# A change to a kernel

A Trainium2 kernel in raw Bass. Each change is traced through the code before it is run; then its result is given, and at the end why.

## The inputs

The reference program's inputs, by name, type and shape:

~~~text
L0_attn_hidden_states: float32 [2, 512, 512]
L0_attn_in_proj_w: float32 [18560, 512]
L0_attn_conv_w: float32 [10240, 1, 4]
L0_attn_conv_b: float32 [10240]
L0_attn_dt_bias: float32 [128]
L0_attn_A_log: float32 [128]
L0_attn_D: float32 [128]
L0_attn_norm_w: float32 [8192]
L0_attn_out_proj_w: float32 [512, 8192]
L0_ffn_base_W: float32 [512, 512]
L0_ffn_gate_W: float32 [28, 512]
L0_ffn_lora_A: float32 [28, 8, 512]
L0_ffn_lora_B: float32 [28, 512, 8]
~~~

## The kernel

This version passes the check below. Parts that the changes do not touch are left out, as marked.

~~~python
from contextlib import ExitStack
import concourse.bass as bass
from concourse import mybir
ALU = mybir.AluOpType
ACT = mybir.ActivationFunctionType
F32 = mybir.dt.float32
F32R = mybir.dt.float32r
BF16 = mybir.dt.bfloat16
U32 = mybir.dt.uint32
P = 128
BATCH = 2
SEQ = 512
HID = 512
HEADS = 128
HEAD_DIM = 64
GROUPS = 8
STATE = 128
D_INNER = HEADS * HEAD_DIM
GROUP_CH = D_INNER // GROUPS
EXPERTS = 28
RANK = 8
SCALING = 16 / RANK
EPS = 1e-5
KT = HID // P
CHUNKS = SEQ // P
STEPS = 2 * CHUNKS
HALF_HEADS = HEADS // GROUPS // 2
HALF_CH = HALF_HEADS * HEAD_DIM
HT = HALF_CH // P
LORA = EXPERTS * RANK
ROUTED = 256
LT = 2
LP = LORA // LT
CUM_ROWS = 3
PAR = 50 + 5 * HT
TILE_STEPS = [[("x1", 2)], [("x1", 3)], [("b", 0)], [("c", 0), ("x0", 0)],
              [("x0", 1)], [("x0", 2), ("x0", 3)], [("x1", 0)], [("x1", 1)]]
LAST_TILE_STEPS = [[("x1", 2)], [("x1", 3)], [], [], [], [], [], []]
FIRST_TILES = [("b", 0), ("c", 0), ("x0", 0), ("x0", 1), ("x0", 2), ("x0", 3), ("x1", 0), ("x1", 1)]
PAR_OF = {("x1", t): 5 * t for t in range(4)} | {("b", 0): 20, ("c", 0): 25} | {
    ("x0", t): 30 + 5 * t for t in range(4)}
PAR_D, PAR_NORM = 50, 50 + 3 * HT
TILES_G = sum(map(len, TILE_STEPS))
TILES_PRO = 1 + len(FIRST_TILES)
TILES_B = TILES_PRO + TILES_G * (GROUPS - 1) + sum(map(len, LAST_TILE_STEPS))
def ring_order(last):
    steps = LAST_TILE_STEPS if last else TILE_STEPS
    order = []
    for s in range(STEPS):
        if not (last and s == STEPS - 1):
            order.append(("gate", s))
        if s >= CHUNKS and not last:
            order.append(("bg", s))
        order += [("tile", s, i) for i in range(len(steps[s]))]
        order.append(("out", s))
    return {k: n for n, k in enumerate(order)}
RING = 3
RING_G = ring_order(False)
RING_LAST = ring_order(True)
HALF_0_TILES = FIRST_TILES.index(("x1", 0))
RING_PRO = {k: n for n, k in enumerate(
    [("dt",)] + [("tile", i) for i in range(HALF_0_TILES)] + [("bg", c) for c in range(CHUNKS)]
    + [("gate",)] + [("tile", i) for i in range(HALF_0_TILES, len(FIRST_TILES))])}
RING_EPI = {("base", c): c for c in range(RING)}
RING_B = len(RING_PRO) + len(RING_G) * (GROUPS - 1) + len(RING_LAST) + len(RING_EPI)
assert len(RING_G) % RING == 0 and TILES_G % 2 == 0
LOADS_B = 1 + 4 * GROUPS - 1 + 2
CREDIT = 2
def layer_kernel(nc, x_in, w_xbc, w_dt, w_gate, w_out, w_base, w_routed, w_lora_b, params,
                 dt_bias, a_log, ident_in, tri_in, rows_rhs_in, rows_lhs_in, expert_ids, out):
    cum_dram = nc.dram_tensor("cum_rows", [HEADS, CUM_ROWS, SEQ], BF16, kind="Internal").ap()
    with ExitStack() as ctx:
        def sb(name, shape, dt=F32):
            return ctx.enter_context(nc.sbuf_tensor(name, shape, dt))
        def ps(name, shape):
            return ctx.enter_context(nc.psum_tensor(name, shape, F32))
        def sem(name):
            return ctx.enter_context(nc.semaphore(name))
# ... lines 79 to 81 left out
        xn_hi = sb("xn_hi", [P, KT, SEQ], F32R)
        xn_lo = sb("xn_lo", [P, KT, SEQ], F32R)
        acc = sb("acc", [P, CHUNKS, HID])
        part = sb("part", [P, CHUNKS, HID])
        x_cm = sb("x_cm", [P, 2, HT, SEQ])
# ... lines 87 to 93 left out
        tile_raw = sb("tile_raw", [P, 2, KT * P])
        tile_hi = sb("tile_hi", [P, 2, KT * P], F32R)
        tile_lo = sb("tile_lo", [P, 2, KT * P], F32R)
        load_raw = sb("load_raw", [P, 4, HID])
# ... lines 98 to 115 left out
        xd = sb("xd", [P, HALF_CH])
# ... lines 117 to 136 left out
        bias = sb("bias", [HEADS, 1])
# ... lines 138 to 155 left out
        ring = ps("ring", [P, RING, 512])
        ps_diff = ps("ps_diff", [P, HALF_HEADS, P])
        ps_x = ps("ps_x", [P, 512])
        ps_y = ps("ps_y", [P, 512])
        ps_s = ps("ps_s", [P, 512])
# ... lines 161 to 165 left out
        x_loaded, cum_stored = sem("x_loaded"), sem("cum_stored")
        par_in, par_done = sem("par_in"), sem("par_done")
        tile_in = [sem("tile_in0"), sem("tile_in1")]
        tile_hi_done, tile_lo_done = sem("tile_hi_done"), sem("tile_lo_done")
        load_in = sem("load_in")
        gate_hi_done, gate_lo_done = sem("gate_hi_done"), sem("gate_lo_done")
# ... lines 172 to 174 left out
        ring_full, ring_free = sem("ring_full"), sem("ring_free")
# ... lines 176 to 189 left out
        var_done, rstd_done = sem("var_done"), sem("rstd_done")
        acc_done = sem("acc_done")
        ln_var, ln_pow, ln_out = sem("ln_var"), sem("ln_pow"), sem("ln_out")
        turned, turned_hi, turned_lo = sem("turned"), sem("turned_hi"), sem("turned_lo")
        dve_link, a_exp = sem("dve_link"), sem("a_exp")
        dt_abs, dt_exp, dt_w, dt_ln, dt_a = (sem(n) for n in ("dt_abs", "dt_exp", "dt_w", "dt_ln", "dt_a"))
        dt_turned = sem("dt_turned")
        cum_ready, cum_exps, cum_sub, cum_split = sem("cum_ready"), sem("cum_exps"), sem("cum_sub"), sem("cum_split")
        acc_zeroed = sem("acc_zeroed")
        routed_ready, base_last = sem("routed_ready"), sem("base_last")
        top_done, prob_exp, hg_done, hg_turned, hgt_done = (
            sem(n) for n in ("top_done", "prob_exp", "hg_done", "hg_turned", "hgt_done"))
        res_in, fin_done, out_stored = sem("res_in"), sem("fin_done"), sem("out_stored")
        def done(b, g, s, back=0):
            return g * STEPS + (CREDIT + b * GROUPS * STEPS + s - back + 1)
        def carried(b, g, s):
            n = 2 * (CHUNKS - 1)
            return g * n + (b * GROUPS * n + (s // CHUNKS) * (CHUNKS - 1) + s % CHUNKS + 1)
        def received(b, g, s):
            return carried(b, g, s - 1)
        def decayed(b, g, s):
            n = 2 * (CHUNKS - 2)
            return g * n + (b * GROUPS * n + (s // CHUNKS) * (CHUNKS - 2) + s % CHUNKS)
        def tile_no(b, g, s, i, last):
            steps = LAST_TILE_STEPS if last else TILE_STEPS
            return g * TILES_G + (b * TILES_B + TILES_PRO + sum(map(len, steps[:s])) + i)
        def tile_slot(b, s, i, last):
            n = tile_no(b, GROUPS - 1 if last else 0, s, i, last)
            return n % 2
        def ring_no(b, g, key, last):
            local = (RING_LAST if last else RING_G)[key]
            return g * len(RING_G) + (b * RING_B + len(RING_PRO) + local)
        def ring_slot(b, key, last):
            return ring_no(b, GROUPS - 1 if last else 0, key, last) % RING
        def first_no(b, i):
            return b * TILES_B + 1 + i
        def ring_pro(b, key):
            return b * RING_B + RING_PRO[key]
        def ring_epi(b, key):
            return (b + 1) * RING_B - len(RING_EPI) + RING_EPI[key]
        def half_no(b, g, h):
            return g * 2 + (b * 2 * GROUPS + h + 1)
        def gate_no(b, g, h):
            return g * 2 + (b * (2 * GROUPS + 2) + h + 1)
        def load_no(b, g, k):
            return g * (16 * 4) + 16 * (b * LOADS_B + 1 + k + 1)
        def par_no(b, g):
            return g + (b * (GROUPS + 1) + 2)
        def bg_no(b, g, c):
            return g * CHUNKS + (b * GROUPS * CHUNKS + c + 1)
        def gate_step(b, g, s):
            return g * STEPS + (b * GROUPS * STEPS + s + 1)
        def chunk(c):
            return slice(c * P, (c + 1) * P)
        def heads(g, s):
            return bass.ds(g * (2 * HALF_HEADS) + (s // CHUNKS) * HALF_HEADS, HALF_HEADS)
        def by_head(ap):
            return ap.rearrange("p (h d) -> p h d", h=HALF_HEADS)
        def over_dim(ap):
            return ap.unsqueeze(2).to_broadcast([P, HALF_HEADS, HEAD_DIM])
        def f(ap):
            return ap.bitcast(F32)
        def cm_of(tile):
            kind, t = tile
            return {"b": b_cm[:, :], "c": c_cm[:, :], "x0": x_cm[:, 0, t, :], "x1": x_cm[:, 1, t, :]}[kind]
        def next_tiles(s, last):
            if s == STEPS - 1:
                return [] if last else TILE_STEPS[0]
            return (LAST_TILE_STEPS if last else TILE_STEPS)[s + 1]
        def is_last(last, s):
            return last and s == STEPS - 1
        def run_groups(eng, body):
            with eng.Fori(0, GROUPS - 1) as g:
                body(g, False)
            body(GROUPS - 1, True)
        block = ctx.enter_context(nc.Block())
        @block.sync
        def _(sp):
# ... lines 268 to 274 left out
            def group_of(tile, g):
                return g if tile in (("x1", 2), ("x1", 3)) else g + 1
            def load_rows(b, g, s):
                sp.wait_ge(diff_done, done(b, g, s, 2))
                hb = g * 2 + s // CHUNKS
                rows = cum_dram[bass.ds(hb * HALF_HEADS, HALF_HEADS)]
                tokens = chunk(s % CHUNKS)
                sp.dma_start(rows_rhs[0:CUM_ROWS, s % 2, :].rearrange("a (q i) -> a q i", i=P),
                             rows.rearrange("q a t -> a q t")[:, :, tokens]).then_inc(rows_in[s % 2], 16)
                sp.dma_start(rows_lhs[CUM_ROWS:CUM_ROWS * (1 + HALF_HEADS), s % 2, :],
                             rows.rearrange("q a t -> (q a) t")[:, tokens]).then_inc(rows_in[s % 2], 16)
            def load_tile(b, tile, n, slot, group):
                kind, t = tile
                row = {"x0": t, "x1": HT + t, "b": 2 * HT, "c": 2 * HT + 1}[kind]
                src = w_xbc[group * (2 * HT + 2) + row] if isinstance(group, int) else \
                    w_xbc[bass.ds(group * (2 * HT + 2) + row, 1)].rearrange("a p n -> (a p) n")
                sp.wait_ge(tile_lo_done, n - 1)
                sp.dma_start(tile_raw[:, slot, :], src).then_inc(tile_in[slot], 16)
            def load(src, split, value):
                sp.wait_ge(split, value)
                sp.dma_start(load_raw[:, :, :].rearrange("p a n -> p (a n)"), src).then_inc(load_in, 16)
            def pick_half(w, g, h):
                if isinstance(g, int):
                    return w[2 * g + h]
                return w[bass.ds(g * 2 + h, 1)].rearrange("a p n -> (a p) n")
            for b in range(BATCH):
                sp.dma_start(par_next[:, :], params[0]).then_inc(par_in, 16)
                n = b * TILES_B
                if b:
                    sp.wait_ge(tile_lo_done, n - 1)
                sp.dma_start(tile_raw[:, n % 2, :], w_dt).then_inc(tile_in[n % 2], 16)
                for i, tile in enumerate(FIRST_TILES):
                    n = first_no(b, i)
                    if n >= 2:
                        load_tile(b, tile, n, n % 2, group_of(tile, -1))
                    else:
                        sp.dma_start(tile_raw[:, n % 2, :], w_xbc[2 * HT]).then_inc(tile_in[n % 2], 16)
                    if i == 0:
                        if b:
                            load(w_gate[0], gate_lo_done, b * (2 * GROUPS + 2))
                        else:
                            sp.dma_start(load_raw[:, :, :].rearrange("p a n -> p (a n)"), w_gate[0]).then_inc(load_in, 16)
                    if i == 2:
                        load(w_out[0], gate_lo_done, gate_no(b, 0, 0))
                        sp.wait_ge(par_done, par_no(b, -1))
                        sp.dma_start(par_next[:, :], params[1]).then_inc(par_in, 16)
                sp.wait_ge(cum_split, b + 1)
                sp.dma_start(cum_dram, cum_parts[:, :, :]).then_inc(cum_stored, 16)
# ... lines 323 to 326 left out
                def body(g, last):
                    for s in range(STEPS):
# ... lines 329 to 333 left out
                        if s == 1:
                            sp.wait_ge(wout_lo_first, half_no(b, g, 0))
                            load(pick_half(w_gate, g, 1), wout_lo_done, half_no(b, g, 0))
                            if not last:
                                sp.wait_ge(par_done, par_no(b, g))
                                sp.dma_start(par_next[:, :], params[bass.ds(g + 2, 1)].rearrange("a p n -> (a p) n")
                                             ).then_inc(par_in, 16)
# ... lines 341 to 351 left out
                run_groups(sp, body)
                sp.wait_ge(gate_lo_done, gate_no(b, GROUPS, 0))
                sp.dma_start(load_raw[:, 0:2, :].rearrange("p a n -> p (a n)"), w_routed).then_inc(load_in, 16)
                sp.wait_ge(y_turned, done(b, GROUPS - 1, STEPS - 1))
                sp.dma_start(x_cm[:, 0, :, :], x_in[b].rearrange("(c p) n -> p c n", p=P)).then_inc(res_in, 16)
                if b < BATCH - 1:
                    sp.wait_ge(acc_done, (b + 1) * GROUPS * CHUNKS)
                    sp.dma_start(part[:, :, :], x_in[b + 1].rearrange("(c p) n -> p c n", p=P)).then_inc(x_loaded, 16)
                for c in range(CHUNKS):
                    sp.wait_ge(fin_done, b * CHUNKS + c + 1)
                    sp.dma_start(out[b, chunk(c), :], x_cm[:, 0, c, :]).then_inc(out_stored, 16)
            sp.wait_ge(out_stored, 16 * BATCH * CHUNKS)
        @block.tensor
        def _(pe):
            def product(dst, pairs_lhs, pairs_rhs, group=False):
                n = len(pairs_lhs)
                for k, ((lh, ll), (rh, rl)) in enumerate(zip(pairs_lhs, pairs_rhs)):
                    nc.tensor.matmul(dst, lh, rh, start=(k == 0), stop=False)
                    nc.tensor.matmul(dst, lh, rl, start=False, stop=False)
                    last = nc.tensor.matmul(dst, ll, rh, start=False, stop=(k == n - 1 and not group))
                return last
            def ring_wait(r):
                if not isinstance(r, int) or r >= RING:
                    pe.wait_ge(ring_free, r - (RING - 1))
            def project_tile(n, slot, r, bank):
                pe.wait_ge(tile_lo_done, n + 1)
                ring_wait(r)
                last = product(ring[:, bank, :],
                               [(tile_hi[:, slot, chunk(k)], tile_lo[:, slot, chunk(k)]) for k in range(KT)],
                               [(xn_hi[:, k, :], xn_lo[:, k, :]) for k in range(KT)])
                last.then_inc(ring_full, 1)
            def gate_product(c, r, bank):
                ring_wait(r)
                product(ring[:, bank, :],
                        [(xn_hi[:, k, chunk(c)], xn_lo[:, k, chunk(c)]) for k in range(KT)],
                        [(wg_hi[:, k, :], wg_lo[:, k, :]) for k in range(KT)]).then_inc(ring_full, 1)
            def out_product(r, bank):
                ring_wait(r)
                product(ring[:, bank, :],
                        [(yt_hi[:, t, :], yt_lo[:, t, :]) for t in range(HT)],
                        [(wo_hi[:, t, :], wo_lo[:, t, :]) for t in range(HT)]).then_inc(ring_full, 1)
            def bg_product(c, r, bank):
                ring_wait(r)
                nc.tensor.transpose(ring[:, bank, 0:P], b_cm[:, chunk(c)], ident[:, :])
                nc.tensor.matmul(ring[:, bank, P:2 * P], b_cm[:, chunk(c)], c_cm[:, chunk(c)],
                                 start=True, stop=True).then_inc(ring_full, 1)
# ... lines 398 to 401 left out
            pe.sem_inc(ydiag_ready, CREDIT)
            pe.sem_inc(y_turned, CREDIT)
            def turn_normed(i, c):
                pe.wait_ge(ln_out, i + 1)
                if i >= 2:
                    pe.wait_ge(turned_lo, i - 1)
                bank = (ps_x, ps_s)[i % 2]
                for k in range(KT):
                    last = nc.tensor.transpose(bank[:, chunk(k)], x_cm[:, 1, c, chunk(k)], ident[:, :])
                last.then_inc(turned, 1)
            for b in range(BATCH):
                for c in range(CHUNKS):
                    turn_normed(2 * CHUNKS * b + c, c)
                pe.wait_ge(turned_lo, 2 * CHUNKS * b + CHUNKS)
                def first_tile(i):
                    n, r = first_no(b, i), ring_pro(b, ("tile", i))
                    project_tile(n, n % 2, r, r % RING)
                n, r = b * TILES_B, ring_pro(b, ("dt",))
                project_tile(n, n % 2, r, r % RING)
                first_tile(0)
                pe.wait_ge(ring_free, r + 1)
                for c in range(CHUNKS):
                    last = nc.tensor.transpose(ps_y[:, chunk(c)], xd[:, chunk(c)], ident[:, :])
                last.then_inc(dt_turned, 1)
                first_tile(1)
                first_tile(2)
                pe.wait_ge(dt_a, b + 1)
                a_all = y_off[:, :]
                nc.tensor.matmul(ps_x[:, :], tri[:, :], a_all, start=True, stop=True)
                nc.tensor.matmul(ps_s[:, :], ones[:, :], a_all, start=True, stop=True)
                for c in range(CHUNKS):
                    last = nc.tensor.matmul(ps_y[:, chunk(c)], a_all[:, chunk(c)], tri[:, :], start=True, stop=True)
                last.then_inc(cum_ready, 1)
                for i in range(3, HALF_0_TILES):
                    first_tile(i)
                for c in range(CHUNKS):
                    if c == 0:
                        pe.wait_ge(conv_done, first_no(b, 1) - b)
                    r = ring_pro(b, ("bg", c))
                    bg_product(c, r, r % RING)
                pe.wait_ge(gate_lo_done, gate_no(b, 0, 0))
                r = ring_pro(b, ("gate",))
                gate_product(0, r, r % RING)
# ... lines 445 to 457 left out
                def carry(g, s):
                    if s % CHUNKS > 0:
                        pe.wait_ge(st_lo_done, carried(b, g, s - 1))
                        product(ps_s[:, :], [(c_hi[:, s % CHUNKS, :], c_lo[:, s % CHUNKS, :])],
                                [(st_hi[:, :], st_lo[:, :])]).then_inc(yoff_ready, 1)
                def open_sum(g, s):
                    pe.wait_ge(dx_done, done(b, g, s))
                    pe.wait_ge(yt_lo_done, done(b, g, s, 1))
                    for t in range(HT):
                        nc.tensor.matmul(ps_y[:, chunk(t)], dx[:, t, :], ident[:, :], is_transpose=True,
                                         start=(t == 0), stop=False, skip_group_check=True)
# ... lines 469 to 532 left out
                def route(c):
                    pe.wait_ge(turned_lo, 2 * CHUNKS * b + CHUNKS + c + 1)
                    if c == 0:
                        pe.wait_ge(gate_lo_done, gate_no(b, GROUPS, 1))
                    product(routed[:, c, :], [(xn_hi[:, k, chunk(c)], xn_lo[:, k, chunk(c)]) for k in range(KT)],
                            [(wo_hi[:, k, 0:ROUTED], wo_lo[:, k, 0:ROUTED]) for k in range(KT)]
                            ).then_inc(routed_ready, 1)
# ... lines 540 to 565 left out
        def _(act):
            def hi_tile(slot, landed):
                act.wait_ge(tile_in[slot], landed)
                nc.scalar.activation(tile_hi[:, slot, :], tile_raw[:, slot, :], ACT.Copy).then_inc(tile_hi_done, 1)
            def hi_load(dst, value, tiles=range(KT), width=HID):
                act.wait_ge(load_in, value)
                for k in tiles:
                    src = load_raw[:, k, :] if width == HID else \
                        load_raw[:, 0:2, :].rearrange("p a n -> p (a n)")[:, k * width:(k + 1) * width]
                    nc.scalar.activation(dst[:, k, 0:width], src, ACT.Copy).then_inc(gate_hi_done, 1)
            def scale_wout(value, norm, tiles=range(HT)):
                act.wait_ge(load_in, value)
                for t in tiles:
                    nc.scalar.activation(load_raw[:, t, :], load_raw[:, t, :], ACT.Copy,
                                         scale=norm[:, t:t + 1]).then_inc(wout_scaled, 1)
            def hi_wout(n, q):
                act.wait_ge(wout_scaled, n * HT)
                nc.scalar.activation(wo_hi[:, 2 * q:2 * q + 2, :], load_raw[:, 2 * q:2 * q + 2, :],
                                     ACT.Copy).then_inc(wout_hi_done, 1)
            def scale_conv(tile, r, bank, buf):
                o = PAR_OF[tile]
                act.wait_ge(ring_full, r + 1)
                nc.scalar.activation(conv[:, buf, :], ring[:, bank, :], ACT.Identity,
                                     bias=par[:, o + 4:o + 5], scale=par[:, o + 3:o + 4]).then_inc(conv_scaled, 1)
            def tanh_conv(r, buf):
                act.wait_ge(ring_free, r + 1)
                nc.scalar.activation(conv_tanh[:, buf, :], conv[:, buf, :], ACT.Tanh).then_inc(conv_tanh_done, 1)
            def tanh_gate(r, bank):
                act.wait_ge(ring_full, r + 1)
                nc.scalar.activation(gate_tanh[:, :], ring[:, bank, :], ACT.Tanh, scale=0.5).then_inc(gate_tanh_done, 1)
            def hi_bg(c, r, bank):
                act.wait_ge(ring_full, r + 1)
                nc.scalar.activation(bt_hi[:, c, :], ring[:, bank, 0:P], ACT.Copy)
                nc.scalar.activation(c_hi[:, c, :], c_cm[:, chunk(c)], ACT.Copy).then_inc(bg_hi_done, 1)
            def hi_turned(i, c):
                act.wait_ge(turned, i + 1)
                nc.scalar.activation(xn_hi[:, :, chunk(c)], (ps_x, ps_s)[i % 2][:, :].rearrange("p (k t) -> p k t", k=KT),
                                     ACT.Copy).then_inc(turned_hi, 1)
            for q in (decay_done, xs_hi_done, mix_hi_done, sq_done, yt_hi_done):
                act.sem_inc(q, CREDIT)
            act.wait_ge(consts_in, 16 * 8)
            nc.scalar.activation(a_b[:, :], alog_b[:, :], ACT.Exp).then_inc(a_exp, 1)
            for b in range(BATCH):
                def first_tile(i):
                    n = first_no(b, i)
                    if i > 0:
                        act.wait_ge(ring_full, ring_pro(b, ("tile", i - 2) if i > 1 else ("dt",)) + 1)
                    elif b:
                        act.wait_ge(conv_done, n - 2 - b + (i == 0))
                    hi_tile(n % 2, 16 * (n // 2 + 1))
                def first_scale(i):
                    n = first_no(b, i)
                    r = ring_pro(b, ("tile", i))
                    if n - 2 - b > 0:
                        act.wait_ge(conv_done, n - 2 - b)
                    scale_conv(FIRST_TILES[i], r, r % RING, n % 2)
                def first_tanh(i):
                    tanh_conv(ring_pro(b, ("tile", i)), first_no(b, i) % 2)
                first_tile(-1)
                first_tile(0)
                hi_load(wg_hi, 16 * (b * LOADS_B + 1))
                for c in range(CHUNKS):
                    hi_turned(2 * CHUNKS * b + c, c)
                r = ring_pro(b, ("dt",))
                act.wait_ge(ring_full, r + 1)
                nc.scalar.activation(xd[:, :], ring[:, r % RING, :], ACT.Identity, bias=bias[:, 0:1]).then_inc(ring_free, 1)
                first_tile(1)
                act.wait_ge(dt_turned, b + 1)
                nc.scalar.activation(y_sum[:, :], ps_y[:, :], ACT.Abs).then_inc(dt_abs, 1)
                act.wait_ge(dt_abs, b + 1)
                nc.scalar.activation(y_sq[:, :], y_sum[:, :], ACT.Exp, scale=-1.0).then_inc(dt_exp, 1)
                act.wait_ge(par_done, par_no(b, -1))
                first_tile(2)
                first_scale(0)
# ... lines 640 to 664 left out
                def split_decay(g, s):
                    act.wait_ge(diff_done, done(b, g, s))
                    act.wait_ge(mix_done, done(b, g, s, 1))
                    nc.scalar.activation(decay[:, :, :], ps_diff[:, :, :], ACT.Abs).then_inc(diff_abs, 1)
                    act.wait_ge(diff_abs, gate_step(b, g, s))
                    nc.scalar.activation(decay[:, :, :], decay[:, :, :], ACT.Exp, scale=-1.0).then_inc(decay_done, 1)
                def hi_xs(g, s):
                    act.wait_ge(xs_done, done(b, g, s))
                    act.wait_ge(ydiag_ready, done(b, g, s, 1))
                    nc.scalar.activation(xs_hi[:, :], xs[:, :], ACT.Copy).then_inc(xs_hi_done, 1)
                def hi_mix(g, s):
                    act.wait_ge(mix_done, done(b, g, s))
                    nc.scalar.activation(mix_hi[:, :, :], mix[:, :, :], ACT.Copy).then_inc(mix_hi_done, 1)
                def hi_xd(g, s):
                    if s % CHUNKS < CHUNKS - 1:
                        act.wait_ge(xd_done, carried(b, g, s))
                        nc.scalar.activation(xd_hi[:, :], xd[:, :], ACT.Copy).then_inc(xd_hi_done, 1)
                def hi_next(g, s, last):
                    for i in range(len(next_tiles(s, last))):
                        slot = tile_slot(b, s + 1, i, last)
                        n0 = tile_no(b, 0, s + 1, i, last)
                        hi_tile(slot, g * (16 * TILES_G // 2) + 16 * (n0 // 2 + 1))
# ... lines 687 to 762 left out
        def _(pool):
            powers = [0]
            def power():
                powers[0] += 1
                pool.wait_ge(ln_var, powers[0])
                nc.gpsimd.tensor_tensor(ln_rstd[:, :], veps[:, :], minus_half[:, :].to_broadcast([P, CHUNKS]),
                                        ALU.pow).then_inc(ln_pow, 1)
            def lo_tile(n, slot):
                pool.wait_ge(tile_hi_done, n + 1)
                nc.gpsimd.tensor_tensor(tile_lo[:, slot, :], tile_raw[:, slot, :], f(tile_hi[:, slot, :]),
                                        ALU.subtract).then_inc(tile_lo_done, 1)
            def lo_load(dst, hi, value, width=HID):
                for k in range(KT):
                    pool.wait_ge(gate_hi_done, value * KT - (KT - 1 - k))
                    src = load_raw[:, k, :] if width == HID else \
                        load_raw[:, 0:2, :].rearrange("p a n -> p (a n)")[:, k * width:(k + 1) * width]
                    last = nc.gpsimd.tensor_tensor(dst[:, k, 0:width], src, f(hi[:, k, 0:width]), ALU.subtract)
                last.then_inc(gate_lo_done, 1)
            def make_dx(which, h, c):
                o = PAR_D + which * HT
                nc.gpsimd.tensor_tensor(dx[:, :, :], x_cm[:, h, :, chunk(c)],
                                        par[:, o:o + HT].unsqueeze(2).to_broadcast([P, HT, P]),
                                        ALU.mult).then_inc(dx_done, 1)
            pool.sem_inc(dx_done, CREDIT)
            pool.sem_inc(xs_lo_done, CREDIT)
            pool.sem_inc(y_done, CREDIT)
            nc.gpsimd.memset(minus_half[:, :], -0.5)
            nc.gpsimd.memset(ones[:, :], 1.0).then_inc(consts_done, 1)
            pool.wait_ge(consts_done, 1)
            for b in range(BATCH):
                for i in range(-1, 1):
                    lo_tile(first_no(b, i), first_no(b, i) % 2)
                power()
                nc.gpsimd.memset(acc[:, :, :], 0.0).then_inc(acc_zeroed, 1)
                lo_load(wg_lo, wg_hi, gate_no(b, 0, 0))
                for i in range(1, len(FIRST_TILES)):
                    lo_tile(first_no(b, i), first_no(b, i) % 2)
                def make_xd(g, s):
                    if s % CHUNKS < CHUNKS - 1:
                        pool.wait_ge(xs_done, done(b, g, s))
                        nc.gpsimd.tensor_tensor(by_head(xd[:, :]), by_head(xs[:, :]),
                                                over_dim(end_dec[:, s % CHUNKS, heads(g, s)]),
                                                ALU.mult).then_inc(xd_done, 1)
                def lo_xs(g, s):
                    pool.wait_ge(xs_hi_done, done(b, g, s))
                    nc.gpsimd.tensor_tensor(xs_lo[:, :], xs[:, :], xs_hi[:, :], ALU.subtract).then_inc(xs_lo_done, 1)
                def lo_xd(g, s):
                    if s % CHUNKS < CHUNKS - 1:
                        pool.wait_ge(xd_hi_done, carried(b, g, s))
                        nc.gpsimd.tensor_tensor(xd_lo[:, :], xd[:, :], f(xd_hi[:, :]),
                                                ALU.subtract).then_inc(xd_lo_done, 1)
                pool.wait_ge(conv_done, first_no(b, HALF_0_TILES - 1) - b)
                make_dx(0, 0, 0)
                pool.wait_ge(cum_exps, 2 * b + 2)
# ... lines 817 to 862 left out
                                                    over_dim(chunk_dec[:, c2, heads(g, s + 1)]),
                                                    ALU.mult).then_inc(state_decayed, 1)
                        for i in range(len(next_tiles(s, last)[:1])):
                            lo_tile(tile_no(b, g, s + 1, i, last), tile_slot(b, s + 1, i, last))
                run_groups(pool, body)
                lo_load(wo_lo, wo_hi, gate_no(b, GROUPS, 1), width=ROUTED)
                for _ in range(3):
                    power()
        @block.vector
        def _(dve):
            links = [0]
            def link(*instructions):
                for ins in instructions:
                    ins.then_inc(dve_link, 1)
                links[0] += len(instructions)
                dve.wait_ge(dve_link, links[0])
            norms = [0]
            def layer_norm(src, ready=None):
                made = []
                for c in range(CHUNKS):
                    if ready:
                        ready(c)
                    made.append(nc.vector.bn_stats(stats[:, c, :], src(c)))
                link(*made)
                link(*[nc.vector.bn_aggr(mv[:, c, :], stats[:, c, :]) for c in range(CHUNKS)])
                nc.vector.tensor_scalar(veps[:, :], mv[:, :, 1], EPS, None, ALU.add).then_inc(ln_var, 1)
                norms[0] += 1
                dve.wait_ge(ln_pow, norms[0])
            def normed(dst, src, c):
                return nc.vector.tensor_scalar(dst, src, mv[:, c, 0:1], ln_rstd[:, c:c + 1], ALU.subtract, ALU.mult)
            def lo_turned(i, c):
                dve.wait_ge(turned_hi, i + 1)
                nc.vector.tensor_tensor(xn_lo[:, :, chunk(c)], (ps_x, ps_s)[i % 2][:, :].rearrange("p (k t) -> p k t", k=KT),
                                        f(xn_hi[:, :, chunk(c)]), ALU.subtract).then_inc(turned_lo, 1)
            def tap_conv(tile, n, b, bank, buf):
                o = PAR_OF[tile]
                dve.wait_ge(conv_scaled, n - b)
                total = conv[:, buf, :]
                for d in (1, 2, 3):
                    if d > 1:
                        dve.wait_ge(conv_tapped, (n - b) * 2 - 2 + d - 1)
                    ins = nc.vector.scalar_tensor_tensor(
                        out=total[:, d:SEQ], in0=ring[:, bank, 0:SEQ - d], scalar=par[:, o + 3 - d:o + 4 - d],
                        in1=total[:, d:SEQ], op0=ALU.mult, op1=ALU.add)
                    ins.then_inc(ring_free if d == 3 else conv_tapped, 1)
            def make_conv(tile, n, b, buf):
                dve.wait_ge(conv_tanh_done, n - b)
                nc.vector.scalar_tensor_tensor(out=cm_of(tile), in0=conv_tanh[:, buf, :], scalar=1.0,
                                               in1=conv[:, buf, :], op0=ALU.add, op1=ALU.mult).then_inc(conv_done, 1)
            def make_gate(slot, bank, value):
                dve.wait_ge(gate_tanh_done, value)
                nc.vector.scalar_tensor_tensor(out=gate[:, slot, :], in0=gate_tanh[:, :], scalar=1.0,
                                               in1=ring[:, bank, :], op0=ALU.add, op1=ALU.mult).then_inc(ring_free, 1)
            def make_bg(c, bank, value):
                dve.wait_ge(bg_hi_done, value)
                nc.vector.tensor_tensor(bt_lo[:, c, :], ring[:, bank, 0:P], f(bt_hi[:, c, :]), ALU.subtract)
                nc.vector.tensor_tensor(gram[:, c, :], ring[:, bank, P:2 * P], tri[:, :], ALU.mult).then_inc(ring_free, 1)
                nc.vector.tensor_tensor(c_lo[:, c, :], c_cm[:, chunk(c)], f(c_hi[:, c, :]),
                                        ALU.subtract).then_inc(bg_lo_done, 1)
            def take_params(b, g):
                dve.wait_ge(par_in, g * 16 + 16 * (b * (GROUPS + 1) + 2))
                if not isinstance(g, int) or g >= 0:
                    dve.wait_ge(dx_done, done(b, g, 0))
                nc.vector.tensor_scalar(par[:, 0:PAR_D], par_next[:, 0:PAR_D], 0.5, None, ALU.mult)
                nc.vector.tensor_copy(par[:, PAR_D:PAR], par_next[:, PAR_D:PAR]).then_inc(par_done, 1)
                dve.wait_ge(par_done, par_no(b, g))
            def take_out(c, half, r, bank):
                dve.wait_ge(ring_full, r + 1)
                if half == 0:
                    nc.vector.tensor_copy(part[:, c, :], ring[:, bank, :]).then_inc(ring_free, 1)
                    return
                nc.vector.tensor_tensor(out_tmp[:, :], ring[:, bank, :], part[:, c, :], ALU.add).then_inc(ring_free, 1)
            def sum_out(c, r, normed):
                dve.wait_ge(rstd_done, normed)
                dve.wait_ge(ring_free, r + 1)
                nc.vector.scalar_tensor_tensor(out=acc[:, c, :], in0=out_tmp[:, :], scalar=rstd[:, c:c + 1],
                                               in1=acc[:, c, :], op0=ALU.mult, op1=ALU.add).then_inc(acc_done, 1)
            for q in (mix_done, mix_lo_done, xs_done, yt_lo_done):
                dve.sem_inc(q, CREDIT)
            dve.wait_ge(consts_in, 16 * 8)
            for slot in range(2):
                nc.vector.tensor_copy(rows_rhs[:, slot, :], decay[:, :, :].rearrange("p h i -> p (h i)"))
                nc.vector.tensor_copy(rows_lhs[:, slot, :], mix[:, 0, :])
            for b in range(BATCH):
                take_params(b, -1)
                dve.wait_ge(x_loaded, 16 * (b + 1))
                layer_norm(lambda c: part[:, c, :])
                for c in range(CHUNKS):
                    normed(x_cm[:, 1, c, :], part[:, c, :], c).then_inc(ln_out, 1)
                for c in range(CHUNKS):
                    lo_turned(2 * CHUNKS * b + c, c)
                def first_tap(i):
                    n, r = first_no(b, i), ring_pro(b, ("tile", i))
                    tap_conv(FIRST_TILES[i], n, b, r % RING, n % 2)
                def first_conv(i):
                    make_conv(FIRST_TILES[i], first_no(b, i), b, first_no(b, i) % 2)
                dve.wait_ge(dt_exp, b + 1)
                nc.vector.tensor_scalar(out_tmp[:, :], y_sq[:, :], 1.0, None, ALU.add).then_inc(dt_w, 1)
                first_tap(0)
                dve.wait_ge(dt_ln, b + 1)
                link(nc.vector.tensor_scalar(xs[:, :], out_tmp[:, :], -1.0, 1e-30, ALU.add, ALU.max))
                link(nc.vector.reciprocal(y_off[:, :], xs[:, :]))
                link(nc.vector.tensor_tensor(state[:, :], y_sum[:, :], y_off[:, :], ALU.mult))
# ... lines 966 to 973 left out
                                               in0=dt_all[:, :, :], scalar=-1.0,
                                               in1=a_b[:, None, :].to_broadcast([P, CHUNKS, HEADS]),
                                               op0=ALU.mult, op1=ALU.mult).then_inc(dt_a, 1)
                first_conv(0)
                first_tap(1)
                first_conv(1)
                dve.wait_ge(cum_exps, 2 * b + 1)
                link(nc.vector.tensor_copy(y_sum[:, :], ps_s[:, :]))
                nc.vector.tensor_tensor(out_tmp[:, :], y_sum[:, :], ps_x[:, :], ALU.subtract).then_inc(cum_sub, 1)
                link(nc.vector.tensor_copy(cum_parts[:, 0, :], ps_y[:, :]))
                link(nc.vector.tensor_tensor(state[:, :], ps_y[:, :], cum_parts[:, 0, :], ALU.subtract))
                link(nc.vector.tensor_copy(cum_parts[:, 1, :], state[:, :]))
                link(nc.vector.tensor_tensor(xs[:, :], state[:, :], cum_parts[:, 1, :], ALU.subtract))
                nc.vector.tensor_copy(cum_parts[:, 2, :], xs[:, :]).then_inc(cum_split, 1)
                if b:
                    dve.wait_ge(out_stored, 16 * CHUNKS * b)
                first_tap(2)
                for i in range(3, HALF_0_TILES):
                    first_tap(i)
                    first_conv(i - 1)
                first_conv(HALF_0_TILES - 1)
                for c in range(CHUNKS):
                    r = ring_pro(b, ("bg", c))
# ... lines 997 to 999 left out
                def make_xs(g, s):
                    dve.wait_ge(x_turned, done(b, g, s))
                    nc.vector.tensor_tensor(by_head(xs[:, :]), by_head(ps_x[:, :]),
                                            over_dim(dt_all[:, s % CHUNKS, heads(g, s)]), ALU.mult).then_inc(xs_done, 1)
                def make_mix(g, s):
                    c = s % CHUNKS
                    dve.wait_ge(decay_done, done(b, g, s))
                    nc.vector.tensor_tensor(mix[:, :, :], decay[:, :, :],
                                            gram[:, c:c + 1, :].to_broadcast([P, HALF_HEADS, P]),
                                            ALU.mult).then_inc(mix_done, 1)
                def lo_mix(g, s):
                    dve.wait_ge(mix_hi_done, done(b, g, s))
                    nc.vector.tensor_tensor(mix_lo[:, :, :], mix[:, :, :], mix_hi[:, :, :],
                                            ALU.subtract).then_inc(mix_lo_done, 1)
# ... lines 1014 to 1036 left out
                def close_step(g, s, last):
                    for i, tile in enumerate((LAST_TILE_STEPS if last else TILE_STEPS)[s]):
                        if tile == ("x1", 0):
                            dve.wait_ge(dx_done, done(b, g, STEPS - 1))
                        make_conv(tile, tile_no(b, g, s, i, last), b, tile_slot(b, s, i, last))
                    take_out(s % CHUNKS, s // CHUNKS, ring_no(b, g, ("out", s), last), ring_slot(b, ("out", s), last))
# ... lines 1043 to 1111 left out
                link(nc.vector.tensor_tensor(pick[:, 0, :, :], pick[:, 0, :, :], pick[:, 1, :, :], ALU.add))
                for c in range(CHUNKS):
                    nc.vector.tensor_tensor(hg[:, c, :].rearrange("p (e r) -> p e r", r=RANK),
                                            routed[:, c, EXPERTS:EXPERTS + LORA].rearrange("p (e r) -> p e r", r=RANK),
                                            pick[:, 0, c, :].unsqueeze(2).to_broadcast([P, EXPERTS, RANK]),
                                            ALU.mult).then_inc(hg_done, 1)
                r = [ring_epi(b, ("base", c)) for c in range(RING)]
                banks = [ring[:, n % RING, :] for n in r] + [ps_s[:, :]]
                def base_ready(c):
                    if c < RING:
                        dve.wait_ge(ring_full, r[c] + 1)
                    else:
                        dve.wait_ge(base_last, b + 1)
                layer_norm(lambda c: banks[c], base_ready)
                for c in range(CHUNKS):
                    if c >= 2:
                        dve.wait_ge(fin_done, b * CHUNKS + c - 1)
                    ins = normed(fin[:, c % 2, :], banks[c], c)
                    if c < RING:
                        ins.then_inc(ring_free, 1)
                        dve.wait_ge(ring_free, r[c] + 1)
                    else:
                        link(ins)
                    nc.vector.tensor_tensor(x_cm[:, 0, c, :], x_cm[:, 0, c, :], fin[:, c % 2, :],
                                            ALU.add).then_inc(fin_done, 1)
def kernel(L0_attn_hidden_states, L0_attn_in_proj_w, L0_attn_conv_w, L0_attn_conv_b, L0_attn_dt_bias,
# ... lines 1138 to 1142 left out
    def hidden_major(w):
        return np.asarray(w).T.reshape(KT, P, -1).transpose(1, 0, 2)
    w_in = np.asarray(L0_attn_in_proj_w)
    bc = GROUPS * STATE
    w_gate = w_in[:D_INNER].reshape(2 * GROUPS, HALF_CH, HID)
# ... lines 1148 to 1150 left out
    w_xbc = np.concatenate([w_x, w_b, w_c], 1).reshape(-1, P, HID)
    w_xbc = np.stack([hidden_major(t).reshape(P, -1) for t in w_xbc])
# ... lines 1153 to 1179 left out
    ins = {
# ... lines 1181 to 1196 left out
        "expert_ids": np.tile(np.arange(EXPERTS, dtype=np.float32), (P, 1)),
# ... lines 1198 to 1200 left out
    for name, a in ins.items():
        arrays[name] = np.ascontiguousarray(a)
        args[name] = nc.dram_tensor(name, a.shape, F32, kind="ExternalInput").ap()
    args["out"] = nc.dram_tensor("out", (BATCH, SEQ, HID), F32, kind="ExternalOutput").ap()
# ... lines 1205 to 1208 left out
~~~

## The check

Each version is built for the chip and then run in the instruction-level simulator with its race detector on. The run must end, and the outputs must be finite and agree with the reference within bounds. A version can fail by a data race, a semaphore race, a deadlock, NaN or inf, wrong values, a read of memory that it has not written, or a refusal by the build. The simulator fills memory that was never written with NaN and refuses most reads of bytes that still belong to an earlier tile. The race detector takes semaphore waits and drains, with what follows from them, as order. Queue order serves between TensorE's matmuls and transposes, except in the row-tile case below; on another engine it does not order a compute instruction's write after an earlier compute instruction's read, whatever the distance. It also counts as data races, when nothing orders them, two engines on one PSUM bank and 32-partition quadrant, reads included; two matmuls from different row tiles of one tiling mode into one bank and quadrant; and two Pool instructions in which different Q7 cores both read or both write the same 16 partitions, the cores being counted from each operand's start partition. A wait on an engine's compute instruction covers its earlier compute instructions. Most reads of SBUF or PSUM bytes last written under another tensor's name are refused, padding included.

## Change 1, to the kernel above

~~~diff
--- before.py
+++ after.py
@@ -297,23 +297,27 @@
                 if isinstance(g, int):
                     return w[2 * g + h]
                 return w[bass.ds(g * 2 + h, 1)].rearrange("a p n -> (a p) n")
-            for b in range(BATCH):
+            def load_first(b):
+                if b:
+                    sp.wait_ge(par_done, par_no(b - 1, GROUPS - 1))
                 sp.dma_start(par_next[:, :], params[0]).then_inc(par_in, 16)
                 n = b * TILES_B
                 if b:
                     sp.wait_ge(tile_lo_done, n - 1)
                 sp.dma_start(tile_raw[:, n % 2, :], w_dt).then_inc(tile_in[n % 2], 16)
-                for i, tile in enumerate(FIRST_TILES):
+                n = first_no(b, 0)
+                if b:
+                    load_tile(b, FIRST_TILES[0], n, n % 2, 0)
+                    load(w_gate[0], gate_lo_done, b * (2 * GROUPS + 2))
+                else:
+                    sp.dma_start(tile_raw[:, n % 2, :], w_xbc[2 * HT]).then_inc(tile_in[n % 2], 16)
+                    sp.dma_start(load_raw[:, :, :].rearrange("p a n -> p (a n)"), w_gate[0]).then_inc(load_in, 16)
+                load_tile(b, FIRST_TILES[1], n + 1, (n + 1) % 2, 0)
+            load_first(0)
+            for b in range(BATCH):
+                for i in range(2, len(FIRST_TILES)):
                     n = first_no(b, i)
-                    if n >= 2:
-                        load_tile(b, tile, n, n % 2, group_of(tile, -1))
-                    else:
-                        sp.dma_start(tile_raw[:, n % 2, :], w_xbc[2 * HT]).then_inc(tile_in[n % 2], 16)
-                    if i == 0:
-                        if b:
-                            load(w_gate[0], gate_lo_done, b * (2 * GROUPS + 2))
-                        else:
-                            sp.dma_start(load_raw[:, :, :].rearrange("p a n -> p (a n)"), w_gate[0]).then_inc(load_in, 16)
+                    load_tile(b, FIRST_TILES[i], n, n % 2, group_of(FIRST_TILES[i], -1))
                     if i == 2:
                         load(w_out[0], gate_lo_done, gate_no(b, 0, 0))
                         sp.wait_ge(par_done, par_no(b, -1))
@@ -357,6 +361,7 @@
                 if b < BATCH - 1:
                     sp.wait_ge(acc_done, (b + 1) * GROUPS * CHUNKS)
                     sp.dma_start(part[:, :, :], x_in[b + 1].rearrange("(c p) n -> p c n", p=P)).then_inc(x_loaded, 16)
+                    load_first(b + 1)
                 for c in range(CHUNKS):
                     sp.wait_ge(fin_done, b * CHUNKS + c + 1)
                     sp.dma_start(out[b, chunk(c), :], x_cm[:, 0, c, :]).then_inc(out_stored, 16)
@@ -405,7 +410,7 @@
                 pe.wait_ge(ln_out, i + 1)
                 if i >= 2:
                     pe.wait_ge(turned_lo, i - 1)
-                bank = (ps_x, ps_s)[i % 2]
+                bank = (ps_x, ps_y)[i % 2]
                 for k in range(KT):
                     last = nc.tensor.transpose(bank[:, chunk(k)], x_cm[:, 1, c, chunk(k)], ident[:, :])
                 last.then_inc(turned, 1)
@@ -423,8 +428,8 @@
                 for c in range(CHUNKS):
                     last = nc.tensor.transpose(ps_y[:, chunk(c)], xd[:, chunk(c)], ident[:, :])
                 last.then_inc(dt_turned, 1)
-                first_tile(1)
-                first_tile(2)
+                for i in range(1, 4):
+                    first_tile(i)
                 pe.wait_ge(dt_a, b + 1)
                 a_all = y_off[:, :]
                 nc.tensor.matmul(ps_x[:, :], tri[:, :], a_all, start=True, stop=True)
@@ -432,7 +437,7 @@
                 for c in range(CHUNKS):
                     last = nc.tensor.matmul(ps_y[:, chunk(c)], a_all[:, chunk(c)], tri[:, :], start=True, stop=True)
                 last.then_inc(cum_ready, 1)
-                for i in range(3, HALF_0_TILES):
+                for i in range(4, HALF_0_TILES):
                     first_tile(i)
                 for c in range(CHUNKS):
                     if c == 0:
@@ -599,7 +604,7 @@
                 nc.scalar.activation(c_hi[:, c, :], c_cm[:, chunk(c)], ACT.Copy).then_inc(bg_hi_done, 1)
             def hi_turned(i, c):
                 act.wait_ge(turned, i + 1)
-                nc.scalar.activation(xn_hi[:, :, chunk(c)], (ps_x, ps_s)[i % 2][:, :].rearrange("p (k t) -> p k t", k=KT),
+                nc.scalar.activation(xn_hi[:, :, chunk(c)], (ps_x, ps_y)[i % 2][:, :].rearrange("p (k t) -> p k t", k=KT),
                                      ACT.Copy).then_inc(turned_hi, 1)
             for q in (decay_done, xs_hi_done, mix_hi_done, sq_done, yt_hi_done):
                 act.sem_inc(q, CREDIT)
@@ -789,10 +794,12 @@
             nc.gpsimd.memset(minus_half[:, :], -0.5)
             nc.gpsimd.memset(ones[:, :], 1.0).then_inc(consts_done, 1)
             pool.wait_ge(consts_done, 1)
-            for b in range(BATCH):
+            def open_sequence(b):
+                power()
                 for i in range(-1, 1):
                     lo_tile(first_no(b, i), first_no(b, i) % 2)
-                power()
+            open_sequence(0)
+            for b in range(BATCH):
                 nc.gpsimd.memset(acc[:, :, :], 0.0).then_inc(acc_zeroed, 1)
                 lo_load(wg_lo, wg_hi, gate_no(b, 0, 0))
                 for i in range(1, len(FIRST_TILES)):
@@ -866,8 +873,11 @@
                             lo_tile(tile_no(b, g, s + 1, i, last), tile_slot(b, s + 1, i, last))
                 run_groups(pool, body)
                 lo_load(wo_lo, wo_hi, gate_no(b, GROUPS, 1), width=ROUTED)
-                for _ in range(3):
-                    power()
+                power()
+                power()
+                if b < BATCH - 1:
+                    open_sequence(b + 1)
+                power()
         @block.vector
         def _(dve):
             links = [0]
@@ -892,7 +902,7 @@
                 return nc.vector.tensor_scalar(dst, src, mv[:, c, 0:1], ln_rstd[:, c:c + 1], ALU.subtract, ALU.mult)
             def lo_turned(i, c):
                 dve.wait_ge(turned_hi, i + 1)
-                nc.vector.tensor_tensor(xn_lo[:, :, chunk(c)], (ps_x, ps_s)[i % 2][:, :].rearrange("p (k t) -> p k t", k=KT),
+                nc.vector.tensor_tensor(xn_lo[:, :, chunk(c)], (ps_x, ps_y)[i % 2][:, :].rearrange("p (k t) -> p k t", k=KT),
                                         f(xn_hi[:, :, chunk(c)]), ALU.subtract).then_inc(turned_lo, 1)
             def tap_conv(tile, n, b, bank, buf):
                 o = PAR_OF[tile]
@@ -939,18 +949,22 @@
                                                in1=acc[:, c, :], op0=ALU.mult, op1=ALU.add).then_inc(acc_done, 1)
             for q in (mix_done, mix_lo_done, xs_done, yt_lo_done):
                 dve.sem_inc(q, CREDIT)
+            def open_sequence(b):
+                dve.wait_ge(x_loaded, 16 * (b + 1))
+                layer_norm(lambda c: part[:, c, :])
+                for c in range(CHUNKS):
+                    normed(x_cm[:, 1, c, :], part[:, c, :], c).then_inc(ln_out, 1)
+                take_params(b, -1)
+            def close_input(b):
+                for c in range(CHUNKS):
+                    lo_turned(2 * CHUNKS * b + c, c)
             dve.wait_ge(consts_in, 16 * 8)
             for slot in range(2):
                 nc.vector.tensor_copy(rows_rhs[:, slot, :], decay[:, :, :].rearrange("p h i -> p (h i)"))
                 nc.vector.tensor_copy(rows_lhs[:, slot, :], mix[:, 0, :])
+            open_sequence(0)
+            close_input(0)
             for b in range(BATCH):
-                take_params(b, -1)
-                dve.wait_ge(x_loaded, 16 * (b + 1))
-                layer_norm(lambda c: part[:, c, :])
-                for c in range(CHUNKS):
-                    normed(x_cm[:, 1, c, :], part[:, c, :], c).then_inc(ln_out, 1)
-                for c in range(CHUNKS):
-                    lo_turned(2 * CHUNKS * b + c, c)
                 def first_tap(i):
                     n, r = first_no(b, i), ring_pro(b, ("tile", i))
                     tap_conv(FIRST_TILES[i], n, b, r % RING, n % 2)
@@ -977,6 +991,7 @@
                 first_conv(0)
                 first_tap(1)
                 first_conv(1)
+                first_tap(2)
                 dve.wait_ge(cum_exps, 2 * b + 1)
                 link(nc.vector.tensor_copy(y_sum[:, :], ps_s[:, :]))
                 nc.vector.tensor_tensor(out_tmp[:, :], y_sum[:, :], ps_x[:, :], ALU.subtract).then_inc(cum_sub, 1)
@@ -987,7 +1002,6 @@
                 nc.vector.tensor_copy(cum_parts[:, 2, :], xs[:, :]).then_inc(cum_split, 1)
                 if b:
                     dve.wait_ge(out_stored, 16 * CHUNKS * b)
-                first_tap(2)
                 for i in range(3, HALF_0_TILES):
                     first_tap(i)
                     first_conv(i - 1)
@@ -1115,6 +1129,8 @@
                                             routed[:, c, EXPERTS:EXPERTS + LORA].rearrange("p (e r) -> p e r", r=RANK),
                                             pick[:, 0, c, :].unsqueeze(2).to_broadcast([P, EXPERTS, RANK]),
                                             ALU.mult).then_inc(hg_done, 1)
+                if b < BATCH - 1:
+                    open_sequence(b + 1)
                 r = [ring_epi(b, ("base", c)) for c in range(RING)]
                 banks = [ring[:, n % RING, :] for n in r] + [ps_s[:, :]]
                 def base_ready(c):
@@ -1123,6 +1139,8 @@
                     else:
                         dve.wait_ge(base_last, b + 1)
                 layer_norm(lambda c: banks[c], base_ready)
+                if b < BATCH - 1:
+                    close_input(b + 1)
                 for c in range(CHUNKS):
                     if c >= 2:
                         dve.wait_ge(fin_done, b * CHUNKS + c - 1)
~~~

### Trace

1. Hunks in order.
   - SP, `load_first(b)`: par_next, tile_raw for the dt tile, FIRST_TILES[0] and FIRST_TILES[1], load_raw with w_gate[0]; a new wait on par_done.
   - SP, tail: `load_first(b + 1)` is issued before the fin_done stores.
   - PE, ACT and DVE, turning: the odd bank goes from ps_s to ps_y.
   - PE prologue: `first_tile(3)` moves ahead of the cum matmuls.
   - Pool: `open_sequence` holds the input power and two lo_tiles; for b+1 it comes before the last power of b.
   - DVE: `open_sequence`/`close_input` for b+1 move into the epilogue of b, around the base layer_norm; `first_tap(2)` moves up.

2. SP counts for b=1. `par_no(0, 7)` = 9, and take_params runs for g = -1 to 7, nine times, so par_next is free. With n = TILES_B, `tile_lo_done >= n - 1` frees the raw slot of tile n-2. The next load_tile waits for n, and the third for TILES_B+1, which is the dt tile's own lo_tile. `gate_lo_done >= 18` equals `gate_no(0, 8, 1)`, the routed lo_load, so load_raw is no longer read by hi or lo. For b=0 the third load waits for `tile_lo_done >= 1`. These waits hold.

3. Can the third load lock SP? It needs Pool's lo_tile of dt, hence ACT's `first_tile(-1)` of batch 1, hence `conv_done >= TILES_B - 3` and a tile_in that SP has already issued. Pool's power before it needs DVE's ln_var, which needs x_loaded, issued earlier on SP. No fin_done stands in that chain among the printed lines. ACT's epilogue lines are left out; nothing printed makes them wait for a store.

4. Pool and DVE power order. DVE norms: input 0, two of the epilogue whose lines are left out, input 1, base. Pool: one power, then two, then `open_sequence(1)`, then one. The counts agree in order. The last power of batch 0 comes after two lo_tiles that need ACT alone, so DVE's base norm is delayed but not locked.

5. Does the base norm overwrite mv or ln_rstd while the input normed instructions read them? On DVE, queue order does not order a write after a read. Between them, take_params ends with `dve.wait_ge(par_done, par_no(b, g))`, and a wait on a DVE instruction covers earlier ones. Pool writes ln_rstd only after the following ln_var. That line closes both.

6. Is x_cm[:, 1] free when normed writes it in the epilogue? PE's turning of the acc chunks reads it; DVE's lo_turned for those chunks waited for turned_hi, which waits for turned. DVE's hg work reads routed, produced after `turned_lo >= 2 * CHUNKS * b + CHUNKS + c + 1`. The old data is finished with. The par bytes rewritten by `take_params(b+1, -1)` were last read for products whose results went into acc.

7. Banks. ps_s now stays with base chunk 3, which DVE reads in both bn_stats and normed; turning goes through ps_x and ps_y. The dt transposes into ps_y come after `turned_lo >= 2*CHUNKS*b + CHUNKS`, so both readers are done. The cum matmul into ps_s waits for dt_a, which DVE gives after its last base read. No bank conflict here.

8. wg_hi. ACT's `hi_load(wg_hi, ...)` for batch 1 precedes hi_turned and now waits only for an early load. Whether PE's base products read wg_hi after ACT's last epilogue wait lies in left-out lines, so nothing is claimed.

9. Prologue moves. `first_tile(3)` has ring number 4, so it waits for `ring_free >= 2`: dt and tile 0, freed by first_tap(0) before dt_a. ACT's order of first_tile(3) and first_scale(2) against cum_exps is left out.

10. Now the ring across the batch border. The base products hold ring numbers RING_B-3, RING_B-2, RING_B-1. DVE frees them by `ins.then_inc(ring_free, 1)` and then waits `dve.wait_ge(ring_free, r[c] + 1)`: RING_B-2, RING_B-1, RING_B. The next user is dt of batch 1, number RING_B, and it is freed by another engine: ACT's `ACT.Identity, bias=bias[:, 0:1]).then_inc(ring_free, 1)`.
    Can ACT's increment arrive before DVE's second and third? Formerly PE's turning for batch 1 needed ln_out, which DVE gave after the whole epilogue, so all three frees came first.

11. In the new order, ln_out and close_input come before the base normed loop. PE's `turned_lo >= 12` is met by close_input, before DVE frees anything. PE's dt project_tile then needs tile_lo_done (Pool's open_sequence, done) and `ring_free >= RING_B - 2`. DVE's normed for c=0 alone brings it to that. PE runs dt, increments ring_full, and ACT increments ring_free, having waited for nothing but ring_full and its own earlier work.
    On DVE, c=1 and c=2 still have to be freed. No line orders ACT's increment after them.

12. Consequences. Value RING_B-1 can be base 0 plus base 1, or base 0 plus dt. DVE's wait after normed c=1, meant to show that fin is written, can be met by ACT's increment. PE's `first_tile(0)`, number RING_B+1, waits `ring_free >= RING_B - 1`, which likewise can be met by ACT's dt free while DVE still reads base bank 1. Does tile_lo_done close it? Tile 0's lo is in Pool's open_sequence, already finished. Does fin_done? Only SP and DVE's own printed lines wait for it. Nothing printed closes it.
    On usual timing DVE's two frees are likely to come before a twelve-matmul product ends, so values may stay right; the order is still missing.

13. Weighing. Two engines increment ring_free without order, while DVE and PE wait on values either increment can meet. That holds in the structure on every schedule. An actual overwrite of base bank 1 would need unusual timing and ranks second; the wg_hi question rests on unseen lines. The forecast is a semaphore race on ring_free at the border between batch 0 and batch 1.

Verdict before the run: it fails with a semaphore race (chance of passing: 8 in 100).

### Result

The version failed with a semaphore race.

~~~text
SemaphoreRace: Activation (I-5388) increments semaphore 120:ring_free from 244 to 245 and is not ordered after DVE (I-8058)'s wait for it >= 243, which can be met by DVE (I-8056) (incremented it to 243) and also by this update: on hardware the wait may pass after either.
~~~

## Trying a fix

Steps 10 to 12 found it: ACT's dt free, number RING_B = 244, raises ring_free from 244 to 245 unordered after DVE's base 1 wait for 243. It must follow all three base frees; holding only ACT also protects first_tile(0)'s wait and keeps PE's dt product early.

~~~diff
--- before.py
+++ after.py
@@ -634,4 +634,6 @@
                 r = ring_pro(b, ("dt",))
                 act.wait_ge(ring_full, r + 1)
+                if b:
+                    act.wait_ge(ring_free, r)
                 nc.scalar.activation(xd[:, :], ring[:, r % RING, :], ACT.Identity, bias=bias[:, 0:1]).then_inc(ring_free, 1)
                 first_tile(1)
~~~

ACT waits for 244, a count only DVE's base frees complete, so its increment follows every increment that the waits for 243 and 244 count. No lock is seen: close_input has its hi_turned copies already, and the base frees need neither dt nor a store. The remaining risk is an order the first report hid, chiefly ACT's early write of wg_hi against PE's base products, which rests on left-out lines. A pass is more likely than not. Chance of passing: 74 in 100.

The patched version passed the check.

The run confirms that holding ACT's free until `ring_free` reaches 244 closes the reported race, with values in bounds; it was not run on a chip. The patch cures the fault. What it gives up is an overlap: ACT's copy into `xd` in batch 1 waits for the last base free. The write of `wg_hi`, a guess at left-out lines, drew no objection. The other hunks were not run alone.

## Why change 1 failed

The rule is the message's: a wait must not be one that different, unordered increments can meet. An increment that the wait did not count is safe when it comes after the wait or after the increments that the wait counted. In the passing kernel `ln_out` for batch 1 came after the whole epilogue, so ACT's free, which stood there too, followed all three base frees.

On a chip an early pass could let DVE read `fin` stale, which the Trainium skill's page "VectorE: DVE Perf Modes" describes for unsynchronised same-engine reads, or let PE write a bank that DVE still reads, a collision by its page "PSUM — Partial Sum Buffer". This needs a late DVE and is unlikely; not run.

The trace in hindsight. The forecast before the first run was right. Steps 10 and 11 decided it and hold; step 12 named the very wait, `RING_B-1` = 243.

Steps 3, 4, 6 and 9 rested partly on left-out epilogue and ACT lines; step 8 left `wg_hi` open. The patched version keeps these moves and passes, so the simulator objects to none of them; the chip is not settled by that. Step 12's second fault, `first_tile(0)` (number 245) passing its wait for 243 early, is absent from the patched version: there only DVE can bring `ring_free` to 243.

To carry over. When a change lets later work start before earlier users of a shared counter have finished, check for each wait on it that every increment which the wait does not count is ordered after that wait or after the increments that it counts, since a count does not say which slot was freed.
